# A change to a kernel

A Trainium2 kernel in raw Bass for eight cores. Each change is traced through the code before it is run; then its result is given, and at the end why.

## The inputs

From the reference program:

~~~python
kernel_name = 'mk_seq_postln_d2_jaxref_1024_09e852'
~~~

The reference program's inputs, by name, type and shape, before any split over the cores:

~~~text
L0_attn_x: float32 [8, 2048, 1024]
L0_attn_wq: float32 [1024, 256]
L0_attn_bq: float32 [256]
L0_attn_wqc: float32 [256, 896]
L0_attn_bqc: float32 [896]
L0_attn_wqr: float32 [1024, 128]
L0_attn_bqr: float32 [128]
L0_attn_wkv: float32 [1024, 256]
L0_attn_bkv: float32 [256]
L0_attn_wkr: float32 [1024, 128]
L0_attn_bkr: float32 [128]
L0_attn_wkc: float32 [256, 896]
L0_attn_bkc: float32 [896]
L0_attn_wv: float32 [256, 1024]
L0_attn_bv: float32 [1024]
L0_attn_wo: float32 [1024, 1024]
L0_attn_bo: float32 [1024]
L0_ffn_Wg: float32 [1024, 32]
L0_ffn_W1: float32 [32, 1024, 512]
L0_ffn_W2: float32 [32, 512, 1024]
L0_ffn_W3: float32 [32, 1024, 512]
L0_ffn_Ws1: float32 [1024, 1024]
L0_ffn_Ws2: float32 [1024, 1024]
L0_ffn_Ws3: float32 [1024, 1024]
L1_attn_wq: float32 [64, 1024]
L1_attn_wk: float32 [64, 1024]
L1_attn_wv: float32 [64, 1024]
L1_attn_wo: float32 [1024, 64]
L1_ffn_w_gate: int32 [3072, 1024]
L1_ffn_w_up: int32 [3072, 1024]
L1_ffn_w_down: int32 [1024, 3072]
~~~

## The kernel

This version passes the check below. Parts that the changes do not touch are left out, as marked.

~~~python
import math
import numpy as np
import ml_dtypes
import concourse.bass as bass
import concourse.mybir as mybir
from concourse.bass import IndirectOffsetOnAxis
from concourse.bass_utils import run_bass_kernel_spmd
F32 = mybir.dt.float32
BF16 = mybir.dt.bfloat16
I32 = mybir.dt.int32
U32 = mybir.dt.uint32
U8 = mybir.dt.uint8
# ... lines 13 to 15 left out
S = 2048
# ... lines 17 to 27 left out
for _c, _dd in UNITS:
    FIRST.append(FIRST[-1] + 4 * (_c + 1))
NSTEP = FIRST[-1]
STEP = []
for _u, (_c, _dd) in enumerate(UNITS):
    for _kb in range(4 * (_c + 1)):
        STEP.append((_u, _c, _dd, _kb))
MASKED = [0]
for _u, _c, _dd, _kb in STEP:
    MASKED.append(MASKED[-1] + (_kb >= 4 * _c))
# ... lines 38 to 40 left out
for _p in range(NSTEP // 2):
    SUMMED.append(SUMMED[-1] + (_p not in PAIR_LAST))
# ... lines 43 to 46 left out
AFTER = {q: p for p, q in enumerate(BEFORE) if q is not None}
# ... lines 48 to 51 left out
HSLOT = {u: i % 2 for i, u in enumerate(SWI)}
BANK = {"b0": 0, "b1": 1, "b2": 2, "b3": 3, "b4": 4, "b5": 5, "f6": 6, "f7": 7,
# ... lines 54 to 61 left out
def loads(p):
    if source(p)[0] in ("sh", "direct"):
        return [("wd", p, i) for i in range(6)]
    return [("wl", p)]
# ... lines 66 to 73 left out
def outproj_items(tt):
    out = []
    for hf in range(2):
        out += [([("op", tt, hf, i)], i == 3) for i in range(4)]
        out[-1][0].append(("oe", tt, hf))
# ... lines 79 to 84 left out
def norm_one(c):
    ta, tb, tc, td = [4 * c + i for i in range(4)]
    op = {tt: outproj_items(tt) for tt in (ta, tb, tc, td)}
    rt = {tt: router_items(tt) for tt in (ta, tb, tc, td)}
    for i in range(3):
        op[tc][i][0].append(("L1", ta, i))
        rt[ta][2 * i][0].append(("L1", tc, i))
    op[tc][5][0].append(("L2", ta))
    op[tc][6][0].append(("L3", ta))
    op[td][2][0].append(("L2", tb))
    op[td][4][0].append(("L3", tb))
    for late, tt in ((tb, tc), (tc, td)):
        rt[late][4][0].append(("L2", tt))
        rt[late][5][0].append(("L3", tt))
    if c:
        op[tb][0][0].insert(0, ("R2", c - 1))
        op[tb][4][0].insert(0, ("R3", c - 1))
        op[tb][6][0].append(("pl", 8 * c - 8))
        op[tb][7][0].append(("pl", 8 * c - 7))
        op[tb] = op[tb][:4] + [([("RX", c - 1), ("pf", c - 1)], True), ([], True)] + op[tb][4:] + slot_table(c - 1)
    out = op[ta] + op[tb] + op[tc] + op[td] + rt[ta] + rt[tb] + rt[tc] + rt[td]
    if c == 2:
        out += [([("R2", c)], True), ([], True), ([], True), ([("RX", c), ("pf", c)], True), ([], True)]
        out += [([("R3", c)], True), ([], True), ([("pl", 8 * c), ("pl", 8 * c + 1)], True)] + slot_table(c)
    return out
def slot_table(c):
    out = [([("hot", 8 * c + i)] + ([("pl", 8 * c + i + 2)] if i < 6 else []), False) for i in range(7)]
    return out + [([("hot", 8 * c + 7), ("tb", c)], True)]
def attention_steps(seq):
# ... lines 114 to 134 stand in the diff
    for c in range(NCH):
        e = FIRST[8 * c + 8]
        put(e + 2, ("SE", c), ("EV", 8 * c + 7))
        if c < 3:
            for i in range(4):
                put(e + 3 + (i if c else i // 2), ("RQ", c, i))
            put(e + (7 if c else 5), ("HL", c))
    queue, held, spread = [], False, []
    for g in range(NSTEP + 3):
        if g < NSTEP:
            seq.append(("S", g))
        if g >= 4 and g % 2 == 0:
            seq += [("X", g - 4), ("X", g - 3), ("SM", (g - 4) // 2)]
        seq += fixed.get(g, [])
        for c in range(3):
            if g == FIRST[8 * c + 8] + (10 if c else 8):
                spread = [("BC", c, dd) for dd in range(8)]
        if spread and not held:
            it = spread.pop(0)
            seq += [it, ("NO",) + it[1:]]
            if not spread:
                queue += norm_one(it[1])
        elif g % 2 or spread:
            for items, closed in queue[:2]:
                seq += items
                held = not closed
# ... lines 161 to 163 left out
def tail_steps(seq):
    def flat(slots):
        return [it for items, closed in slots for it in items]
    def gu(c, m):
        return [("gu", SH0, c, m)]
    def up(c, m):
        return [("up", SH0, c, m)]
    def dn(c, m):
        return [("dn", SH0, c, 2 * m), ("dn", SH0, c, 2 * m + 1)]
    def rows(tt):
        return [("tp", tt, 0, 0), ("tp", tt, 0, 1), ("te", tt, 0), ("tp", tt, 1, 0), ("tp", tt, 1, 1), ("te", tt, 1),
                ("xt", tt)]
    def logits(tt):
        return [("rt", tt, 0), ("rt", tt, 1), ("rl", tt)]
    def fold(tt):
        return [("rm", tt), ("re", tt)]
    seq += [("lt", c) for c in range(3)]
    seq += [("RQ", 3, i) for i in range(4)] + [("HL", 3)] + gu(0, 0) + gu(0, 1)
    for dd in range(8):
        seq += [("BC", 3, dd), ("NO", 3, dd)]
        if dd % 2:
            seq += [("ly3", 12 + dd // 2)]
        if dd == 4:
            seq += up(0, 0)
    seq += up(0, 1) + gu(0, 2) + [("cast", 14)] + loads(1)
# ... lines 189 to 195 stand in the diff
    seq += [("R2", 3)] + gu(2, 0) + [("RX", 3), ("pf", 3)] + up(2, 0) + gu(2, 1) + [("R3", 3)]
    seq += [("pl", 24), ("pl", 25)] + up(2, 1) + gu(2, 2)
    for j in range(24, 32):
        seq += [("hot", j)] + ([("pl", j + 2)] if j < 30 else [])
        if j == 25:
            seq += up(2, 2) + gu(2, 3)
        if j == 27:
            seq += up(2, 3) + dn(1, 1)
        if j == 29:
            seq += dn(1, 2) + dn(1, 3)
# ... lines 206 to 212 stand in the diff
def expert_steps(seq):
    late = loads(AFTER[0])
    for e in range(EXP):
        for m in range(4):
            seq.append(("eg", e, m))
            if e and m < 3:
                seq += [("ed", e - 1, 2 * m), ("ed", e - 1, 2 * m + 1), ("sc", 3 * (e - 1) + m)]
            if e + 1 < EXP and m < 3:
                b = 3 * (e + 1) + m
                seq.append(("tr", b))
                if b + NXG < NBLK:
                    seq.append(("gt", b + NXG))
            if e and m == 2:
                late += loads(AFTER[e]) if e in AFTER and AFTER[e] < FF0 else []
                if e == 27:
                    seq += [("lx2", c) for c in range(3)]
            take = 1 + m % 2
            seq += late[:take]
            late = late[take:]
    return late
def combine_steps(seq, late):
    for c in range(NCH):
        for m in range(4):
            seq.append(("gu", SH1, c, m))
            if c == 0:
# ... lines 238 to 241 left out
            else:
# ... lines 243 to 245 left out
                if (c, m) == (1, 1):
                    seq += late + loads(AFTER[31])
                if (c, m) == (2, 0):
                    seq += loads(AFTER[32])
    for tt in range(12, 16):
        combine_tile(seq, tt)
    seq += loads(AFTER[SH1])
    seq += [("Q", 0), ("M2b", 15), ("t2", 14), ("kv", 13), ("kv", 14), ("t2", 15), ("Q", 1), ("My", 15),
            ("kv", 15), ("en",), ("Q", 2), ("LM", 0), ("LM", 1), ("Q", 3)]
def combine_tile(seq, tt):
    for hf in range(2):
        seq.append(("dc", tt, hf))
    if tt + NYR < 16:
        seq.append(("yl", tt + NYR))
    seq.append(("M2a", tt))
    if tt >= 1:
        seq.append(("M2b", tt - 1))
    if tt >= 2:
        seq.append(("t2", tt - 2))
    if tt >= 3:
        seq.append(("kv", tt - 3))
def last_steps(seq):
# ... lines 268 to 271 left out
    for tt in range(4):
# ... lines 273 to 276 left out
    for i, (p, c) in enumerate(FFN_UNITS):
        for m in range(4):
            seq.append(("gu", p, c, m))
            tt = 4 * c + 4 + m
            if p == FF0 and c < 3:
                if m >= 2:
                    seq.append(("t3", tt - 2))
                seq += out(tt)
                if m:
                    seq.append(("N2b", tt - 1))
            if p == FF0 + 1 and c < 3:
                seq += [[("N2b", 4 * c + 7), ("t3", 4 * c + 6)], [("t3", 4 * c + 7)], [], []][m]
            if i:
                q, b = FFN_UNITS[i - 1]
                seq += [("dn", q, b, 2 * m), ("dn", q, b, 2 * m + 1)]
                if q == NPASS - 1:
                    seq.append(("Za", 4 * b + m))
                    if 4 * b + m:
                        seq.append(("Zb", 4 * b + m - 1))
                if m == 3 and b == 3 and q in AFTER:
                    seq += loads(AFTER[q])
    for t in range(4):
        seq += [("dn", NPASS - 1, 3, 2 * t), ("dn", NPASS - 1, 3, 2 * t + 1), ("Za", 12 + t), ("Zb", 11 + t)]
    seq.append(("Zb", 15))
def build_sequence():
    seq = []
    for c in range(NCH):
        seq += [("A", c, m) for m in (4, 5)] + [("RP", c, nm) for nm in "qk"] \
            + [("A", c, m) for m in range(4)] + [("G7", c)] + ([("B", c - 2)] if c >= 2 else [])
        if c + 2 < NCH:
# ... lines 307 to 321 stand in the diff
    combine_steps(seq, late)
    last_steps(seq)
    return seq
SEQ = build_sequence()
class SelfSem:
    def __init__(self, eng, handle):
        self.eng = eng
        self.handle = handle
        self.n = 0
    def mark(self, instr):
        self.n += 1
        return instr.then_inc(self.handle, 1)
    def wait(self):
        self.eng.wait_ge(self.handle, self.n)
class Kern:
    def __init__(self):
        nc = bass.Bass("TRN2", target_bir_lowering=False, dynamic_dma_scratch_size=8192)
        self.nc = nc
        self.sems = {}
        self.filled = {}
        self.taken = {}
        self.done = {}
        d = {}
        def din(name, shape, dt=F32):
            d[name] = nc.dram_tensor(name, shape, dt, kind="ExternalInput").ap()
        def dmid(name, shape, dt):
# ... lines 348 to 370 left out
        def sb(name, shape, dt):
            return nc.alloc_sbuf_tensor(name, shape, dt).ap()
        self.psum = nc.alloc_psum_tensor("psum", [128, 4096], F32).ap()
        self.bA = sb("bA_s", [128, 6], F32)
        self.bqc = sb("bqc_s", [128, 7], F32)
        self.bkc = sb("bkc_s", [128, 7], F32)
        self.tri = sb("tri_s", [128, 128], BF16)
        self.upper = sb("upper_s", [128, 128], BF16)
        self.identb = sb("identb_s", [128, 128], BF16)
        self.identf = sb("identf_s", [128, 128], F32)
        self.normsel = sb("normsel_s", [128, 64], BF16)
        self.sumsel = sb("sumsel_s", [128, 60], BF16)
        self.pairsel = sb("pairsel_s", [128, 64], BF16)
        self.diagsel = sb("diagsel_s", [128, 8], F32)
        self.iota = sb("iota_s", [128, 128], F32)
        self.number = sb("number_s", [128, 64], F32)
        self.wg = sb("wg_s", [128, 256], F32)
        self.foldsel = sb("foldsel_s", [128, 32], F32)
        self.negmb = sb("negmb", [128, 32], F32)
        self.nr = sb("nr", [128, 8], F32)
        self.diag = sb("diag", [128, 8], F32)
        self.mhalf = sb("mhalf", [128, 1], F32)
        self.st = sb("st", [128, 4 * 24], F32)
        self.lgc = sb("lgc", [128, 128], F32)
        self.m8 = sb("m8", [128, 32], F32)
        self.ix8 = sb("ix8", [128, 32], U32)
        self.ixf = sb("ixf", [128, 16], F32)
        self.t4 = sb("t4", [128, 16], F32)
        self.se = sb("se", [128, 4], F32)
        self.pos = sb("pos", [128, 16], F32)
        self.jj = sb("jj", [128, 16], F32)
        self.lane = sb("lane", [128, 16], F32)
        self.blk = sb("blk", [128, 16], F32)
# ... lines 404 to 410 stand in the diff
        return self.scr[:, off:off + elems * size].bitcast(dt)
    def memory(self):
        f = lambda off, n: self.at(off, n, F32)
        h = lambda off, n: self.at(off, n, BF16)
        self.y = f(0, 16 * 1024).rearrange("p (t d) -> p t d", t=16)
        self.wA = h(0, 6 * 1024).rearrange("p (m k n) -> p m k n", m=6, k=8)
        self.wc = {"k": h(12288, 1792).rearrange("p (k n) -> p k n", k=2),
# ... lines 418 to 425 stand in the diff
        self.k = h(98304, 32 * 512).rearrange("p (c d n) -> p c d n", c=4, d=8)
        self.v = h(131072, 128 * 128).rearrange("p (t d n) -> p t d n", t=16, d=8)
        self.wo = h(163840, 8192).rearrange("p (k n) -> p k n", k=8)
        self.sq = h(163840, 16 * 512).rearrange("p (i n) -> p i n", i=16)
        self.cos = [f(180224 + 4096 * i, 512) for i in range(2)]
        self.sin = [f(182272 + 4096 * i, 512) for i in range(2)]
        self.rot = {"q": f(188416, 512), "k": f(190464, 512)}
        self.rope = {"q": f(192512, 512), "k": f(194560, 512)}
        self.E = [h(180224 + 2048 * i, 1024).rearrange("p (i n) -> p i n", i=2) for i in range(NE)]
        self.xb = [h(o, 1024) for o in (190464, 206848)]
        self.hot = [f(190464 + 1024 * i, 256).rearrange("p (s n) -> p s n", s=2) for i in range(2)]
        self.val = [f(192512 + 1536 * i, 384).rearrange("p (s w b) -> p s w b", s=2, w=2) for i in range(2)]
        self.xtf = [f(o, 1024).rearrange("p (k n) -> p k n", k=8) for o in (192512, 90112)]
        self.sub = f(192512, 128)
        self.oh = h(193024, 512)
        self.tmp = f(194048, 512)
        self.xtb = [h(o, 1024).rearrange("p (k n) -> p k n", k=8) for o in (196608, 208896)]
        self.bo_f = f(196608, 1024)[64:65, :]
        self.biassel = h(203776, 128)[64:128, :]
        self.lgt = f(198656, 128)
        self.mtot = f(199168, 32)
        self.bo2 = h(200704, 1024)[64:128, :]
        self.ones = f(202752, 128)
        self.rec = f(203776, 512)[0:64, :]
        self.hl = h(205824, 512)
        self.xT = h(98304, 16 * 1024).rearrange("p (t k n) -> p t k n", t=16, k=8)
# ... lines 452 to 469 left out
        self.kv = h(94208, 2048).rearrange("p (t n) -> p t n", t=16)
# ... lines 471 to 476 left out
    def bank(self, slot, n=1):
        b = BANK[slot]
        return self.psum[:, b * 512:(b + n) * 512]
    def take(self, slot, key):
        n = self.taken.get(slot, 0)
        self.taken[slot] = n + 1
        self.filled[key] = (slot, n + 1)
        return n, self["free_" + slot], self["full_" + slot]
    def use(self, key):
        slot, n = self.filled[key]
        return self["full_" + slot], n, self["free_" + slot], slot
    def stats(self, tt):
        return self.st[:, (tt % 4) * 24:(tt % 4) * 24 + 24]
def pass_end(p):
    if SH0 < p < SH1:
        return ("ed", p - 1, 5)
    return ("dc", 15, 1) if p == SH1 else ("dn", p, 3, 7)
def fslot(i):
    return "f6" if i % 2 == 0 else "f7"
def xtf(K, tt):
    return K.xtf[tt % 2 if tt >= 12 else 0]
def filler(tt, i):
    return "f7" if tt < 12 else fslot(i)
def wait_pass(K, eng, p):
    if BEFORE[p] is not None:
        full, n, free, slot = K.use(pass_end(BEFORE[p]))
        eng.wait_ge(full, n)
    elif p == 1:
        eng.wait_ge(K["ctx"], NSTEP)
    elif p == 2:
        eng.wait_ge(K["ctx"], NSTEP)
        full, n, free, slot = K.use(("op", 15, 1))
        eng.wait_ge(full, n)
    elif p == 3:
# ... lines 511 to 522 stand in the diff
    for k in range(8):
        if order == 0 and k % 4 == 0:
            t.wait_ge(K["xt%d_%d" % (c % 2, k // 4)], 16 * (c // 2 + 1))
        mm = t.matmul(K.bank(slot), K.wA[:, m, k, :], x[:, k, :], start=(k == 0), stop=(k == 7))
    mm.then_inc(full, 1)
def pe_value(K, t, c, j):
    tt, hf = j // 2, j % 2
    if c == 0 and j == 0:
        t.wait_ge(K["wv"], 16)
# ... lines 532 to 543 stand in the diff
    nm, m = ("k", i) if i < 7 else ("q", i - 7)
    if c == 0 and i == 0:
        t.wait_ge(K["wkc"], 16)
    if c == 0 and i == 7:
        t.wait_ge(K["wqc"], 16)
# ... lines 549 to 559 stand in the diff
    mm.then_inc(full, 1)
def pe_norms(K, t, c, w, h):
    slot = "f7" if c == 3 else fslot(w)
    if h == 0:
        n, free, full = K.take(slot, ("N", c, w))
        if c == 0 and w == 0:
            t.wait_ge(K["const"], 16 * 14)
        if n:
            t.wait_ge(free, n)
    t.wait_ge(K["sq" + "qk"[w]], 8 * c + 4 * h + 4)
    for j in range(4):
        mm = t.matmul(K.bank(slot)[32 * j:32 * j + 32, :], K.normsel[:, 32 * h:32 * h + 32],
                      K.sq[:, 8 * w + 4 * h + j, :], start=(h == 0), stop=(h == 1))
    if h == 1:
        mm.then_inc(K["full_" + slot], 1)
def pe_bound(K, t, c):
    n, free, full = K.take("f7", ("B", c))
    t.wait_ge(free, n)
    t.wait_ge(K["diag"], c + 1)
# ... lines 579 to 587 stand in the diff
    j = max(kb - 4 * c, 0)
    ps = K.psum[:, (g % 2) * 1024:(g % 2 + 1) * 1024].rearrange("p (i n) -> p i n", i=2)
    for i in range(2):
        po = 64 * i
        mm = t.matmul(ps[:, i, 128 * j:512],
                      K.k[po:po + 64, kb // 4, dd, (kb % 4) * 128:(kb % 4 + 1) * 128],
                      K.q[po:po + 64, c, dd, 128 * j:512], start=True, stop=True)
    mm.then_inc(K["score"], 1)
def pe_context(K, t, g):
    u, c, dd, kb = STEP[g]
    nkb = 4 * (c + 1)
    if kb >= 4 * c:
# ... lines 600 to 607 stand in the diff
        mm = t.matmul(ps[64 * i:64 * i + 64, 128 * j:512], K.v[:, kb, dd, 64 * i:64 * i + 64],
                      K.E[g % NE][:, i, 128 * j:512], start=(kb == 0), stop=(kb == nkb - 1))
    mm.then_inc(K["ctx"], 1)
def pe_sums(K, t, pair):
    u, c, dd, kb = STEP[2 * pair]
    if dd == 0 and kb == 0:
        n, free, full = K.take("f6", ("SM", c))
        t.wait_ge(free, n)
    sel = K.sumsel[:, 28 - 4 * dd:60 - 4 * dd]
    for odd in (1, 0):
        j = max(kb + odd - 4 * c, 0)
        for i in range(2):
            row = 64 * odd + 32 * i
            mm = t.matmul(K.bank("f6")[row:row + 32, 128 * j:512], sel,
                          K.E[(2 * pair + odd) % NE][:, i, 128 * j:512],
                          start=(dd == 0 and kb == 0), stop=(dd == 7 and kb + 2 == 4 * (c + 1)))
    mm.then_inc(K["full_f6" if pair in PAIR_LAST else "summed"], 1)
def pe_broadcast(K, t, c, dd):
    slot = "f7" if c < 3 else fslot(dd)
    n, free, full = K.take(slot, ("BC", c, dd))
    t.wait_ge(free, n)
    t.wait_ge(K["hl"], c + 1)
    for i in range(2):
        r = 32 * i + 4 * dd
        mm = t.matmul(K.bank(slot)[64 * i:64 * i + 64, :], K.pairsel[:, r:r + 1].broadcast_to([128, 64]),
                      K.hl, start=True, stop=True)
# ... lines 634 to 642 left out
    slot = filler(tt, hf)
    if i == 0:
        n, free, full = K.take(slot, ("op", tt, hf))
# ... lines 646 to 650 left out
        mm = t.matmul(K.bank(slot), K.q[:, c, k, r * 128:(r + 1) * 128],
                      K.wo[:, k, hf * 512:(hf + 1) * 512], start=False, stop=(k == 7))
# ... lines 653 to 655 left out
    slot = filler(tt, hf)
    if i == 0:
        n, free, full = K.take(slot, ("tp", tt, hf))
# ... lines 659 to 663 left out
        mm = t.transpose(K.bank(slot)[:, j * 128:(j + 1) * 128], K.y[:, tt, k * 128:(k + 1) * 128],
                         K.identf)
    if i == 1:
        mm.then_inc(K["full_" + slot], 1)
def pe_router(K, t, tt, i):
    slot = filler(tt, tt)
    if i == 0:
        n, free, full = K.take(slot, ("rt", tt))
        t.wait_ge(free, n)
        for hf in range(2):
            f, m, evacuated, s = K.use(("tp", tt, hf))
            t.wait_ge(evacuated, m)
    for j in range(4):
        k = 4 * i + j
        mm = t.matmul(K.bank(slot)[32 * j:32 * j + 32, 0:128], K.wg[:, k * 32:(k + 1) * 32], xtf(K, tt)[:, k, :],
                      start=(i == 0), stop=(i == 1))
# ... lines 680 to 683 left out
    slot = filler(4 * c, 1)
    if i == 0:
        n, free, full = K.take(slot, ("tb", c))
# ... lines 687 to 689 left out
        mm = t.matmul(K.bank(slot)[:, 0:192], K.hot[j % 2][:, q, :], K.val[j % 2][:, q, :, :],
                      start=(i == 0 and q == 0), stop=(i == 7 and q == 1))
    mm.then_inc(K["full_" + slot if i == 7 else "placed"], 1)
def pe_router_fold(K, t, tt):
    slot = filler(tt, tt + 1)
    n, free, full = K.take(slot, ("rm", tt))
    t.wait_ge(free, n)
    f, m, evacuated, s = K.use(("rt", tt))
    t.wait_ge(evacuated, m)
    t.matmul(K.bank(slot)[:, 0:32], K.lgt, K.foldsel, start=True, stop=True).then_inc(full, 1)
def pe_prefix(K, t, c):
    slot = filler(4 * c, 0)
    n, free, full = K.take(slot, ("pf", c))
    t.wait_ge(free, n)
    t.wait_ge(K["M"], c + 1)
    ones = K.sumsel[:, 28:29].broadcast_to([128, 128])
    for r in range(4):
        o = K.bank(slot)[:, r * 32:(r + 1) * 32]
        mm = t.matmul(o, K.upper, K.M[:, r * 32:(r + 1) * 32], start=True, stop=False)
        for s in range(r):
            mm = t.matmul(o, ones, K.M[:, s * 32:(s + 1) * 32], start=False, stop=False)
        mm = t.matmul(o, ones, K.mrun, start=False, stop=True)
    mm.then_inc(full, 1)
def act_proj(K, a, c, m):
    full, n, free, slot = K.use(("A", c, m))
# ... lines 715 to 721 stand in the diff
    full, n, free, slot = K.use(("C", c, i))
    a.wait_ge(full, n)
    dst = K.k[:, c, m, :] if nm == "k" else K.q[:, c, m, :]
    b = K.bkc if nm == "k" else K.bqc
    a.activation(dst, K.bank(slot), AF.Gelu, bias=b[:, m:m + 1]).then_inc(free, 1)
def act_rope_gelu(K, a, c):
    a.wait_ge(K["roped"], 2 * c + 2)
    a.activation(K.q[:, c, 7, :], K.rope["q"], AF.Gelu).then_inc(K["g7"], 1)
    a.activation(K.k[:, c, 7, :], K.rope["k"], AF.Gelu).then_inc(K["g7"], 1)
def act_exp(K, a, g):
    u, c, dd, kb = STEP[g]
    a.wait_ge(K["score"], g + 1)
    if dd == 0 and kb == 0:
        full, n, copied, slot = K.use(("B", c))
        a.wait_ge(copied, n)
    if g >= NE:
        pair = (g - NE) // 2
        if pair in PAIR_LAST:
            full, n, copied, slot = K.use(("SM", PAIR_LAST[pair]))
            a.wait_ge(full, n)
        else:
            a.wait_ge(K["summed"], SUMMED[pair + 1])
    j = max(kb - 4 * c, 0)
    ps = K.psum[:, (g % 2) * 1024:(g % 2 + 1) * 1024].rearrange("p (i n) -> p i n", i=2)
    a.activation(K.E[g % NE][:, :, 128 * j:512], ps[:, :, 128 * j:512], AF.Exp,
# ... lines 747 to 766 left out
def dve_rope(K, v, c, nm):
    m = 4 if nm == "q" else 5
    full, n, free, slot = K.use(("A", c, m))
    if c == 0 and nm == "q":
        v.wait_ge(K["bias"], 16 * 4)
    if nm == "q":
# ... lines 773 to 776 left out
    ps, sin, r, x = K.bank(slot), K.sin[c % 2], K.rot[nm], K.rope[nm]
# ... lines 778 to 782 left out
def dve_value(K, v, c, j):
    tt, hf = 4 * c + j // 2, j % 2
    full, n, free, slot = K.use(("V", c, j))
# ... lines 786 to 789 left out
def dve_square(K, v, c, dd):
    if dd < 7:
        full, n, free, slot = K.use(("C", c, dd))
# ... lines 793 to 795 left out
    if c and dd == 0:
        full, n, free, slot = K.use(("N", c - 1, 1))
# ... lines 798 to 800 left out
def dve_norm_max(K, v, own, c, w):
    full, n, free, slot = K.use(("N", c, w))
# ... lines 803 to 812 left out
    full, n, free, slot = K.use(("B", c))
    v.wait_ge(full, n)
    v.tensor_copy(K.negmb[:, c * 8:(c + 1) * 8], K.bank(slot)[:, 0:8]).then_inc(free, 1)
def dve_mask(K, v, g):
    u, c, dd, kb = STEP[g]
    j = kb - 4 * c
# ... lines 819 to 822 left out
def dve_evac(K, v, u):
# ... lines 824 to 826 left out
        full, n, normed, slot = K.use(("BC", c - 1, dd))
        v.wait_ge(normed, n)
    v.tensor_copy(K.cx[:, dd, :], K.bank("d%d" % (4 + u % 2))).then_inc(K["cxe"], 1)
def dve_sums(K, v, c):
    full, n, free, slot = K.use(("SM", c))
# ... lines 832 to 842 left out
    full, n, free, slot = K.use(("SM", c))
# ... lines 844 to 849 left out
        full, n, free, slot = K.use(("BC", c - 1, 7))
# ... lines 851 to 854 left out
def dve_norm(K, v, c, dd):
    full, n, free, slot = K.use(("BC", c, dd))
    v.wait_ge(full, n)
    v.wait_ge(K["cxe"], 8 * c + dd + 1)
# ... lines 859 to 866 left out
def dve_outproj(K, v, tt, hf):
    full, n, free, slot = K.use(("op", tt, hf))
    if hf == 0:
        v.wait_ge(K["ly%d" % (tt // 4) if tt < 12 else "ly3_%d" % (tt - 12)], 16)
# ... lines 871 to 908 left out
    full, n, free, slot = K.use(("tp", tt, hf))
# ... lines 910 to 921 left out
        full, n, free, slot = K.use(("tp", tt, hf))
# ... lines 923 to 928 left out
        full, n, copied, slot = K.use(("tb", 2))
# ... lines 930 to 934 left out
    full, n, free, slot = K.use(("tp", tt, 1))
# ... lines 936 to 942 left out
        full, n, free, slot = K.use(("tp", tt, hf))
# ... lines 944 to 946 left out
    full, n, free, slot = K.use(("rt", tt))
# ... lines 948 to 953 left out
    full, n, free, slot = K.use(("pf", c))
# ... lines 955 to 979 left out
    v.scalar_tensor_tensor(K.lane, K.jj, -128.0, K.pos, ALU.mult, ALU.add).then_inc(K["slot"], 1)
# ... lines 981 to 999 left out
    full, n, free, slot = K.use(("tb", c))
# ... lines 1001 to 1005 left out
    prior, m, added, s = K.use(("tb", c - 1))
# ... lines 1007 to 1020 left out
    full, n, free, slot = K.use(("rm", tt))
# ... lines 1022 to 1025 left out
        full, n, free, slot = K.use(("rm", 4 * c + r))
# ... lines 1027 to 1055 left out
def pe_gate_up(K, t, p, c, m):
    s = SET[p]
    if m == 0:
# ... lines 1059 to 1066 left out
        elif p == FF0:
            for tt in (4 * c + 2, 4 * c + 3):
                full, n, evacuated, slot = K.use(("t3", tt))
                t.wait_ge(evacuated, n)
    slot = "p%d" % (m % 2)
    n, free, full = K.take(slot, ("gu", p, c, m))
# ... lines 1073 to 1082 left out
def pe_down(K, t, p, c, j):
# ... lines 1084 to 1090 left out
    slot = "d%d" % (4 + hf)
    n, free, full = K.take(slot, ("dn", p, c, j))
    if n:
        t.wait_ge(free, n)
    else:
        t.wait_ge(K["cxe"], 32)
    for k in range(4):
        mm = t.matmul(K.bank(slot), hb[:, k, r * 128:(r + 1) * 128],
                      K.w2[s][:, k, hf * 512:(hf + 1) * 512], start=(k == 0), stop=(k == 3))
# ... lines 1100 to 1108 left out
    slot = "d%d" % (4 + hf)
    n, free, full = K.take(slot, ("dc", tt, hf))
    t.wait_ge(free, n)
    for k in range(4):
        mm = t.matmul(K.bank(slot), hb[:, k, r * 128:(r + 1) * 128],
                      K.w2[s][:, k, hf * 512:(hf + 1) * 512], start=(k == 0), stop=False)
    t.wait_ge(K["yr%d" % (tt % NYR)], 16 * (tt // NYR + 1))
    for j in range(4):
        mm = t.matmul(K.bank(slot), K.identb, K.yr[tt % NYR][:, j, hf * 512:(hf + 1) * 512], start=False, stop=(j == 3))
    mm.then_inc(full, 1)
def pe_expert_gate_up(K, t, e, m):
    p = e + 1
    s = SET[p]
    if m == 0:
        t.wait_ge(K[LOADED[p][0]], LOADED[p][1])
        for b in (3 * e + 1, 3 * e + 2):
            full, n, evacuated, slot = K.use(("tr", b))
            t.wait_ge(evacuated, n)
    slot = "p%d" % (m % 2)
    n, free, full = K.take(slot, ("eg", e, m))
# ... lines 1129 to 1144 left out
    slot = "d%d" % (4 + hf)
    n, free, full = K.take(slot, ("ed", e, j))
    t.wait_ge(free, n)
    for k in range(4):
        mm = t.matmul(K.bank(slot), hb[:, k, r * 128:(r + 1) * 128],
                      K.w2[s][:, k, hf * 512:(hf + 1) * 512], start=(k == 0), stop=(k == 3))
    mm.then_inc(full, 1)
def pe_rows(K, t, b):
    slot = fslot(b)
    n, free, full = K.take(slot, ("tr", b))
# ... lines 1155 to 1157 left out
        mm = t.transpose(K.bank(slot).bitcast(BF16)[:, k * 128:(k + 1) * 128],
                         K.xg[b % NXG][:, k * 128:(k + 1) * 128], K.identb)
    mm.then_inc(full, 1)
def pe_rows_back(K, t, tt, norm):
    slot = "d%d" % (4 + tt % 2) if norm == 3 and tt < 4 else fslot(tt)
    n, free, full = K.take(slot, ("t%d" % norm, tt))
# ... lines 1164 to 1166 left out
        mm = t.transpose(K.bank(slot).bitcast(BF16)[:, k * 128:(k + 1) * 128],
                         K.xb2[tt % 2][:, k * 128:(k + 1) * 128], K.identb)
    mm.then_inc(full, 1)
def pe_keyval(K, t, tt):
    slot = fslot(tt)
    n, free, full = K.take(slot, ("kv", tt))
    t.wait_ge(free, n)
    f, m, evacuated, s = K.use(("t2", tt))
    t.wait_ge(evacuated, m)
# ... lines 1176 to 1178 left out
        mm = t.matmul(K.bank(slot)[:, 0:128], K.xT[:, tt, k, :], K.l1wkv[:, k, :],
                      start=(k == 0), stop=(k == 7))
    mm.then_inc(full, 1)
def pe_query(K, t, c):
    slot = "d%d" % (4 + c % 2)
    n, free, full = K.take(slot, ("Q", c))
    t.wait_ge(free, n)
    for tt in (4 * c + 2, 4 * c + 3):
        f, m, evacuated, s = K.use(("t2", tt))
        t.wait_ge(evacuated, m)
    o = K.bank(slot)[0:64, :].rearrange("p (t n) -> p t n", t=4)
    for k in range(8):
        mm = t.matmul(o, K.l1wq[:, k, :], K.xT[:, 4 * c:4 * c + 4, k, :], start=(k == 0), stop=(k == 7))
    mm.then_inc(full, 1)
def pe_energy(K, t):
    n, free, full = K.take("p0", ("en",))
    t.wait_ge(free, n)
    for tt in (14, 15):
        f, m, evacuated, s = K.use(("kv", tt))
        t.wait_ge(evacuated, m)
    for tt in range(16):
        mm = t.matmul(K.bank("p0")[0:64, 0:64], K.kv[:, tt, 64:128], K.kv[:, tt, 0:64],
                      start=(tt == 0), stop=(tt == 15))
    mm.then_inc(full, 1)
def pe_linear_map(K, t, hf):
    slot = fslot(hf)
    n, free, full = K.take(slot, ("LM", hf))
    t.wait_ge(free, n)
    f, m, evacuated, s = K.use(("en",))
    t.wait_ge(evacuated, m)
    t.matmul(K.bank(slot)[0:64, :], K.en, K.l1wo[:, hf * 512:(hf + 1) * 512], start=True,
             stop=True).then_inc(full, 1)
def pe_linear_out(K, t, tt, hf):
    slot = lslot(tt, hf)
    n, free, full = K.take(slot, ("ou", tt, hf))
    t.wait_ge(free, n)
    f, m, evacuated, s = K.use(("LM", hf))
    t.wait_ge(evacuated, m)
    f, m, evacuated, s = K.use(("Q", tt // 4))
    t.wait_ge(evacuated, m)
# ... lines 1219 to 1221 left out
    full, n, free, slot = K.use(("gu", p, c, m))
# ... lines 1223 to 1229 left out
    full, n, free, slot = K.use(("eg", e, m))
# ... lines 1231 to 1234 left out
    full, n, free, slot = K.use(("tr", b))
# ... lines 1236 to 1242 left out
    full, n, free, slot = K.use(("ed", e, j))
# ... lines 1244 to 1257 left out
    full, n, free, slot = K.use(("t3", tt - 2) if tt >= 2 else ("t2", tt + 14))
# ... lines 1259 to 1267 left out
    full, n, free, slot = K.use(("t%d" % norm, tt))
# ... lines 1269 to 1272 left out
    full, n, free, slot = K.use(("Q", c))
# ... lines 1274 to 1277 left out
    full, n, free, slot = K.use(("LM", 1))
# ... lines 1279 to 1288 left out
    full, n, free, slot = K.use(("gu", p, c, m))
# ... lines 1290 to 1292 left out
def dve_down(K, v, p, c, j):
    full, n, free, slot = K.use(("dn", p, c, j))
    tt, hf = 4 * c + j // 2, j % 2
# ... lines 1296 to 1302 left out
    else:
        f, m, added, s = K.use(("dn", p - 1, c, j))
# ... lines 1305 to 1314 left out
    full, n, free, slot = K.use(("eg", e, m))
# ... lines 1316 to 1322 left out
    full, n, free, slot = K.use(("ed", e, j))
# ... lines 1324 to 1332 left out
def dve_combine(K, v, tt, hf):
    full, n, free, slot = K.use(("dc", tt, hf))
    f, m, added, s = K.use(("dn", SH0, tt // 4, 2 * (tt % 4) + hf))
# ... lines 1336 to 1342 left out
    full, n, free, slot = K.use(("ou", tt, hf))
# ... lines 1344 to 1361 left out
    prior = ("t%d" % norm, tt - 2) if tt >= 2 else ("t%d" % (norm - 1), tt + 14)
    if prior in K.filled:
        full, n, free, slot = K.use(prior)
# ... lines 1365 to 1367 left out
def dve_keyval(K, v, tt):
    full, n, free, slot = K.use(("kv", tt))
    v.wait_ge(full, n)
    v.tensor_copy(K.kv[:, tt, :], K.bank(slot)[:, 0:128]).then_inc(free, 1)
def dve_energy(K, v):
    full, n, free, slot = K.use(("en",))
# ... lines 1374 to 1376 left out
    full, n, free, slot = K.use(("LM", 0))
# ... lines 1378 to 1404 left out
def tensor_program(K, t):
    for it in SEQ:
        kind, at = it[0], it[1:]
        if kind == "A":
            pe_proj(K, t, *at)
        elif kind == "V":
# ... lines 1411 to 1413 left out
        elif kind == "N":
# ... lines 1415 to 1439 left out
        elif kind == "dn":
# ... lines 1441 to 1451 left out
        elif kind == "kv":
# ... lines 1453 to 1461 left out
def scalar_program(K, a):
    for it in SEQ:
        kind, at = it[0], it[1:]
        if kind == "A" and at[1] < 4:
# ... lines 1466 to 1474 left out
        elif kind == "L2" and at[0] >= 12:
# ... lines 1476 to 1502 left out
def vector_program(K, v):
    own = SelfSem(v, K["dve"])
    v.memset(K.mrun, 0.0)
    for it in SEQ:
# ... lines 1507 to 1511 left out
        elif kind == "V":
# ... lines 1513 to 1517 left out
        elif kind == "NQ":
            dve_norm_max(K, v, own, at[0], 0)
        elif kind == "NM":
# ... lines 1521 to 1538 left out
        elif kind == "L1":
            dve_norm1_stats(K, v, own, *at)
        elif kind == "L2" and at[0] < 12:
# ... lines 1542 to 1562 left out
        elif kind == "dn":
# ... lines 1564 to 1570 left out
        elif kind in ("M2a", "N2a", "Za"):
            dve_aggregate(K, v, at[0], {"M": 2, "N": 3, "Z": 4}[kind[0]])
        elif kind == "M2b" or (kind == "N2b" and at[0] >= 4):
            dve_norm_row(K, v, at[0], 2 if kind == "M2b" else 3)
        elif kind == "kv":
# ... lines 1576 to 1589 left out
def pool_square(K, g, c, dd):
    if dd < 7:
        full, n, free, slot = K.use(("C", c, 7 + dd))
# ... lines 1593 to 1595 left out
    if c and dd == 0:
        full, n, free, slot = K.use(("N", c - 1, 0))
# ... lines 1598 to 1600 left out
def pool_bound(K, g, own, c):
    for w in range(2):
        full, n, free, slot = K.use(("N", c, w))
# ... lines 1604 to 1612 left out
        full, n, free, slot = K.use(("B", c - 1))
        g.wait_ge(full, n)
    g.tensor_scalar(K.diag, K.diagsel, nr(6), None, ALU.mult).then_inc(K["diag"], 1)
def pool_cast(K, g, k):
    if k >= 2:
        g.wait_ge(K["cast%d" % (k % 2)], 16 * (k // 2))
    if k == 14:
        g.wait_ge(K["ly3_1"], 16)
    g.dma_start(K.stage[k], K.d["wex"][STAGED[k]],
                max_dma_last_dim=4096).then_inc(K["cast%d" % (k % 2)], 16)
# ... lines 1623 to 1631 left out
        full, n, free, slot = K.use(("gu", SH0, 3, 3))
        g.wait_ge(full, n)
    g.memset(K.xg[i], 0.0).then_inc(K["xgz"], 1)
def pool_gather(K, g, b):
# ... lines 1636 to 1644 left out
        full, n, free, slot = K.use(("tr", b - NXG))
        g.wait_ge(full, n)
    g.indirect_dma_start(K.xg[b % NXG], None, K.xn1, IndirectOffsetOnAxis(K.token[:, b:b + 1], 0),
                         bounds_check=K.edge["rows"], oob_is_err=False).then_inc(K["xg%d" % (b % NXG)], 16)
def pool_scatter(K, g, b):
    for hf in range(2):
        full, n, evacuated, slot = K.use(("ed", b // 3, 2 * (b % 3) + hf))
        g.wait_ge(evacuated, n)
# ... lines 1653 to 1655 left out
def pool_weights(K, g, p, i):
    s, (kind, w) = SET[p], source(p)
    if p == SH0 and i in (0, 4):
        full, n, free, slot = K.use(("op", 7 if i == 0 else 11, 1))
# ... lines 1660 to 1662 left out
    src = K.d["wsh" if kind == "sh" else "wex"][w][:, 2048 * i:2048 * (i + 1)]
    if i < 4:
        g.dma_start(K.w13f[s][:, 2048 * i:2048 * (i + 1)], src).then_inc(K[LOADED[p][0]], 16)
    else:
        g.dma_start(K.w2f[s][:, 2048 * (i - 4):2048 * (i - 3)], src).then_inc(K[LOADED[p][3]], 16)
# ... lines 1668 to 1679 left out
def gpsimd_program(K, g):
    own = SelfSem(g, K["pool"])
    K.edge = {"rows": g.to_reg(S - 1), "pairs": g.to_reg(4 * S - 1)}
# ... lines 1683 to 1692 left out
    for it in SEQ:
        kind, at = it[0], it[1:]
        if kind == "lx":
            full, n, free, slot = K.use(("A", at[0] - 2, 3))
# ... lines 1697 to 1702 left out
        elif kind == "NM":
            pool_bound(K, g, own, *at)
        elif kind == "lwo":
            for w in range(2):
                full, n, free, slot = K.use(("N", 3, w))
                g.wait_ge(full, n)
            g.dma_start(K.wo, K.d["wo"].rearrange("p (k n) -> p k n", k=8)).then_inc(K["wo"], 16)
        elif kind == "cast":
            pool_cast(K, g, *at)
        elif kind == "gt":
# ... lines 1713 to 1721 left out
        elif kind in ("M2a", "N2a", "Za"):
            pool_rstd(K, g, own, at[0], {"M": 2, "N": 3, "Z": 4}[kind[0]])
def sync_rope_tables(K, s, c):
    s.dma_start(K.cos[c % 2], K.d["ropecos"][:, c * 512:(c + 1) * 512]).then_inc(K["cs%d" % (c % 2)], 16)
    s.dma_start(K.sin[c % 2], K.d["ropesin"][:, c * 512:(c + 1) * 512]).then_inc(K["cs%d" % (c % 2)], 16)
def sync_constants(K, s):
    d = K.d
    for i in range(2):
        s.wait_ge(K["xt0_%d" % i], 16)
    s.dma_start(K.normsel, d["normsel"]).then_inc(K["const"], 16)
    s.dma_start(K.ones, d["ones"]).then_inc(K["const"], 16)
    s.dma_start(K.diagsel, d["diagsel"]).then_inc(K["const"], 16)
    s.dma_start(K.sumsel, d["sumsel"]).then_inc(K["const"], 16)
    s.dma_start(K.pairsel, d["pairsel"]).then_inc(K["const"], 16)
    s.dma_start(K.tri, d["tri"]).then_inc(K["const"], 16)
    s.dma_start(K.upper, d["upper"]).then_inc(K["const"], 16)
    s.dma_start(K.identb, d["identb"]).then_inc(K["const"], 16)
    s.dma_start(K.identf, d["identf"]).then_inc(K["const"], 16)
    s.dma_start(K.iota, d["iota"]).then_inc(K["const"], 16)
    s.dma_start(K.number, d["number"]).then_inc(K["const"], 16)
    s.dma_start(K.wg, d["wg"]).then_inc(K["const"], 16)
    s.dma_start(K.biassel, d["biassel"]).then_inc(K["const"], 16)
    s.dma_start(K.foldsel, d["foldsel"]).then_inc(K["const"], 16)
    sync_rope_tables(K, s, 1)
    s.dma_start(K.bo_f, d["bo"]).then_inc(K["bo"], 16)
def sync_rows_in(K, s, c):
# ... lines 1748 to 1753 stand in the diff
    s.dma_start(K.y[:, 4 * c:4 * c + 4, :],
                K.d["xr"].rearrange("(t p) d -> p t d", p=128)[:, 4 * c:4 * c + 4, :]).then_inc(
                    K["ly%d" % c], 16)
def sync_last_rows_in(K, s, tt):
    full, n, normed, slot = K.use(("BC", 3, 2 * (tt - 12) + 1))
    s.wait_ge(normed, n)
    full, n, normed, slot = K.use(("BC", 3, 2 * (tt - 12)))
    s.wait_ge(normed, n)
    s.dma_start(K.y[:, tt, :], K.d["xr"][tt * 128:(tt + 1) * 128, :]).then_inc(K["ly3_%d" % (tt - 12)], 16)
def sync_weights(K, s, p):
    wait_pass(K, s, p)
    k = STAGED.index(p - 1)
    s.wait_ge(K["cast%d" % (k % 2)], 16 * (k // 2 + 1))
    s.dma_start(K.w13f[SET[p]], K.stage[k][:, 0:8192]).then_inc(K[LOADED[p][0]], 16)
    s.dma_start(K.w2f[SET[p]], K.stage[k][:, 8192:12288]).then_inc(K[LOADED[p][3]], 16)
def sync_tokens(K, s, c, again):
    if not again:
        s.wait_ge(K["score"], FIRST[31] + 4 * (c + 1))
        for i in range(2):
            s.wait_ge(K["x1s%d" % i], 16 * (2 * c + 2))
    elif c < 3:
        full, n, free, slot = K.use(("ed", 26, 5))
        s.wait_ge(full, n)
    else:
        for i in range(NOG):
# ... lines 1779 to 1786 left out
        full, n, free, slot = K.use(("dc", tt - NYR, 1))
# ... lines 1788 to 1790 left out
def sync_program(K, s):
# ... lines 1792 to 1798 left out
    for it in SEQ:
# ... lines 1800 to 1803 left out
        elif kind == "ly":
# ... lines 1805 to 1807 left out
        elif kind == "L2":
# ... lines 1809 to 1832 left out
    K = Kern()
# ... lines 1834 to 1852 left out
def prep_shared(inputs):
    f = np.float32
    bf = ml_dtypes.bfloat16
    a = {nm: np.asarray(inputs["L0_attn_" + nm], f) for nm in
# ... lines 1857 to 1891 left out
    w = {nm: np.asarray(inputs["L0_ffn_" + nm], f) for nm in ("Wg", "W1", "W2", "W3", "Ws1", "Ws2", "Ws3")}
# ... lines 1893 to 1898 left out
    gate, up = (np.asarray(inputs["L1_ffn_w_" + nm]).T for nm in ("gate", "up"))
# ... lines 1900 to 1902 left out
    l1 = {nm: np.asarray(inputs["L1_attn_" + nm], f).T for nm in ("wq", "wk", "wv", "wo")}
# ... lines 1904 to 1907 left out
def kernel(**inputs):
    x = np.asarray(inputs["L0_attn_x"], np.float32)
    shared = prep_shared(inputs)
    K = build_program()
    in_maps = []
    for c in range(8):
# ... lines 1914 to 1917 left out
        in_maps.append(m)
    res = run_bass_kernel_spmd(K.nc, in_maps, core_ids=list(range(8)))
    return np.stack([np.asarray(r["y_out"]) for r in res.results], axis=0)
~~~

## The check

Each version is built for the chip and then run in the instruction-level simulator with its race detector on. The run must end, and the outputs must be finite and agree with the reference within bounds. A version can fail by a data race, a semaphore race, a deadlock, NaN or inf, wrong values, a read of memory that it has not written, or a refusal by the build. The simulator fills memory that was never written with NaN and refuses most reads of bytes that still belong to an earlier tile.

## Change 1, to the kernel above

~~~diff
--- before.py
+++ after.py
@@ -114,21 +114,20 @@
     fixed = {}
     def put(g, *items):
         fixed.setdefault(g, []).extend(items)
-    put(12, *[("N", 3, 0, h) for h in range(2)], ("NQ", 3))
-    put(14, *[("N", 3, 1, h) for h in range(2)])
-    put(15, ("NM", 3))
+    for k in range(24):
+        put(1 + 3 * k // 2, ("V", 1 + k // 8, k % 8))
+    put(9, *[("N", 3, 0, h) for h in range(2)], ("NQ", 3))
+    put(12, *[("N", 3, 1, h) for h in range(2)], ("NM", 3))
     put(3, ("B", 2))
-    put(18, ("lwo",))
+    put(13, ("lwo",), ("cast", 2))
     put(24, ("B", 3))
-    put(19, ("cast", 2))
-    put(22, ("cast", 3))
-    for k in range(4, 10):
-        put(46 + 25 * (k - 4), ("cast", k))
+    put(40, ("ly", 1), ("ly", 2))
+    for k in range(3, 11):
+        put(20 + 20 * (k - 3), ("cast", k))
     put(188, *[("wd", SH0, i) for i in range(4)])
-    for k in range(10, 13):
-        put(206 + 25 * (k - 10), ("cast", k))
+    for k in range(11, 14):
+        put(200 + 22 * (k - 11), ("cast", k))
     put(270, ("wd", SH0, 4), ("wd", SH0, 5))
-    put(288, ("cast", 13))
     for u in range(31):
         if u % 8 != 7:
             put(FIRST[u + 1] + 2, ("EV", u))
@@ -189,7 +188,7 @@
     seq += flat(outproj_items(12)) + up(0, 2) + gu(0, 3) + flat(outproj_items(13))
     seq += [("L1", 12, i) for i in range(3)] + up(0, 3) + gu(1, 0)
     seq += flat(outproj_items(14)) + [("L3", 12), ("L2", 12), ("L3", 13)] + dn(0, 0) + flat(outproj_items(15))
-    seq += loads(2) + rows(12) + [("L2", 13)] + dn(0, 1) + rows(13) + [("L1", 14, i) for i in range(3)]
+    seq += loads(2) + [("cast", 15)] + rows(12) + [("L2", 13)] + dn(0, 1) + rows(13) + [("L1", 14, i) for i in range(3)]
     seq += up(1, 0) + gu(1, 1) + logits(12) + [("L3", 14), ("L2", 14)] + dn(0, 2) + fold(12) + logits(13)
     seq += [("L3", 15)] + up(1, 1) + dn(0, 3) + fold(13) + rows(14) + [("L2", 15)] + gu(1, 2) + rows(15)
     seq += logits(14) + up(1, 2) + gu(1, 3) + fold(14) + logits(15) + up(1, 3) + dn(1, 0) + fold(15)
@@ -206,7 +205,7 @@
     seq += [("tb", 3)] + [("gt", b) for b in range(4)] + loads(3)
     for m in range(4):
         seq += gu(3, m) + up(3, m) + dn(2, m)
-    seq += [("gt", 4), ("gt", 5), ("cast", 15)]
+    seq += [("gt", 4), ("gt", 5)]
     seq += dn(3, 0) + dn(3, 1) + dn(3, 2) + dn(3, 3)
     for b in range(3):
         seq += [("tr", b), ("gt", b + NXG)]
@@ -307,15 +306,13 @@
             seq.append(("lx", c + 2))
         if c == 1:
             seq += [("cast", 0), ("cast", 1)]
-        for j in range(8):
-            seq.append(("V", c, j))
-            if c and j % 2:
-                seq.append(("N", c - 1, j // 4, j // 2 % 2))
-        if c:
-            seq += [("NQ", c - 1), ("NM", c - 1)]
+        if c == 0:
+            seq += [("V", 0, j) for j in range(8)]
+        else:
+            seq += [("N", c - 1, w, h) for w in range(2) for h in range(2)] + [("NQ", c - 1), ("NM", c - 1)]
         for i in range(14):
             seq.append(("C", c, i))
-    seq += [("ly", 0), ("ly", 1), ("ly", 2)]
+    seq += [("ly", 0)]
     attention_steps(seq)
     tail_steps(seq)
     late = expert_steps(seq)
@@ -404,7 +401,7 @@
         self.wt = sb("wt", [128, 16], F32)
         self.M = sb("M", [128, 128], BF16)
         self.mrun = sb("mrun", [128, 32], BF16)
-        self.scr = sb("scratch", [128, 210944], U8)
+        self.scr = sb("scratch", [128, 212992], U8)
         self.memory()
     def at(self, off, elems, dt):
         size = 2 if dt == BF16 else 4
@@ -418,8 +415,10 @@
                    "q": h(15872, 1792).rearrange("p (k n) -> p k n", k=2)}
         self.wv = h(19456, 2048).rearrange("p (k n) -> p k n", k=2)
         self.xt = [h(23552 + 8192 * i, 4096).rearrange("p (k n) -> p k n", k=8) for i in range(2)]
-        self.lat = {"kv": h(39936, 1024).rearrange("p (k n) -> p k n", k=2),
-                    "q": h(41984, 1024).rearrange("p (k n) -> p k n", k=2)}
+        self.lat = {("kv", c): h(o, 1024).rearrange("p (k n) -> p k n", k=2)
+                    for c, o in enumerate((39936, 206848, 208896, 210944))}
+        for c in range(4):
+            self.lat["q", c] = h(41984, 1024).rearrange("p (k n) -> p k n", k=2)
         self.bv_b = f(44032, 1024)
         self.cx = f(49152, 8 * 512).rearrange("p (d n) -> p d n", d=8)
         self.q = h(65536, 32 * 512).rearrange("p (c d n) -> p c d n", c=4, d=8)
@@ -511,12 +510,14 @@
         eng.wait_ge(K["score"], NSTEP)
         full, n, free, slot = K.use(("gu", SH0, 2, 3))
         eng.wait_ge(full, n)
+def p_slot(c, i):
+    return "b%d" % ((i if c == 0 else 28 + 20 * (c - 1) + (i if i < 6 else i - 8)) % 6)
 def pe_proj(K, t, c, m):
     x = K.xt[c % 2]
     if c == 0:
         t.wait_ge(K["wA%d" % m], 16)
     order = (m - 4) % 6
-    slot = "b%d" % ((28 * c + order) % 6)
+    slot = p_slot(c, order)
     n, free, full = K.take(slot, ("A", c, m))
     if n:
         t.wait_ge(free, n)
@@ -532,12 +533,12 @@
     if j == 0:
         full, n, evacuated, slot = K.use(("A", c, 1))
         t.wait_ge(evacuated, n)
-    slot = "b%d" % ((28 * c + 6 + j) % 6)
+    slot = p_slot(0, 6 + j) if c == 0 else "f7"
     n, free, full = K.take(slot, ("V", c, j))
     if n:
         t.wait_ge(free, n)
     for k in range(2):
-        mm = t.matmul(K.bank(slot), K.lat["kv"][:, k, tt * 128:(tt + 1) * 128],
+        mm = t.matmul(K.bank(slot), K.lat["kv", c][:, k, tt * 128:(tt + 1) * 128],
                       K.wv[:, k, hf * 512:(hf + 1) * 512], start=(k == 0), stop=(k == 1))
     mm.then_inc(full, 1)
 def pe_content(K, t, c, i):
@@ -549,11 +550,11 @@
     if i == 7:
         full, n, evacuated, slot = K.use(("A", c, 3))
         t.wait_ge(evacuated, n)
-    slot = "b%d" % ((28 * c + 14 + i) % 6)
+    slot = p_slot(c, 14 + i)
     n, free, full = K.take(slot, ("C", c, i))
     if n:
         t.wait_ge(free, n)
-    src = K.lat["kv"] if nm == "k" else K.lat["q"]
+    src = K.lat["kv" if nm == "k" else "q", c]
     for k in range(2):
         mm = t.matmul(K.bank(slot), K.wc[nm][:, k, m * 128:(m + 1) * 128], src[:, k, :],
                       start=(k == 0), stop=(k == 1))
@@ -579,9 +580,10 @@
     t.matmul(K.bank("f7")[:, 0:8], K.ones, K.diag, start=True, stop=True).then_inc(full, 1)
 def pe_score(K, t, g):
     u, c, dd, kb = STEP[g]
+    if g < 2:
+        for b in (2 * g, 2 * g + 1):
+            t.wait_ge(K["free_b%d" % b], K.taken["b%d" % b])
     if g == 0:
-        for b in range(6):
-            t.wait_ge(K["free_b%d" % b], K.taken["b%d" % b])
         t.wait_ge(K["g7"], 8)
     if g >= 2:
         t.wait_ge(K["exp"], g - 1)
@@ -600,8 +602,11 @@
         t.wait_ge(K["msk"], MASKED[g + 1])
     else:
         t.wait_ge(K["exp"], g + 1)
-    if kb == 0 and u >= 2:
-        t.wait_ge(K["cxe"], u - 1)
+    if kb == 0:
+        if u < 2:
+            t.wait_ge(K["free_b%d" % (4 + u)], K.taken["b%d" % (4 + u)])
+        else:
+            t.wait_ge(K["cxe"], u - 1)
     j = max(kb - 4 * c, 0)
     ps = K.bank("d%d" % (4 + u % 2))
     for i in range(2):
@@ -715,7 +720,7 @@
     a.wait_ge(full, n)
     if c == 0 and m == 0:
         a.wait_ge(K["bias"], 16 * 4)
-    a.activation(K.lat["kv" if m < 2 else "q"][:, m % 2, :], K.bank(slot), AF.Gelu,
+    a.activation(K.lat["kv" if m < 2 else "q", c][:, m % 2, :], K.bank(slot), AF.Gelu,
                  bias=K.bA[:, m:m + 1]).then_inc(free, 1)
 def act_content(K, a, c, i):
     nm, m = ("k", i) if i < 7 else ("q", i - 7)
@@ -1748,6 +1753,7 @@
     if c == 0:
         full, n, free, slot = K.use(("C", 3, 13))
         s.wait_ge(full, n)
+    if c == 1:
         for j in (6, 7):
             full, n, evacuated, slot = K.use(("V", 3, j))
             s.wait_ge(evacuated, n)
~~~

### Trace

1. Hunks in order.
- `attention_steps`: V for chunks 1 to 3 moves to g = 1 + 3k//2. N(3), NM(3), `lwo`, casts and `ly` 1, 2 shift.
- `tail_steps`, two hunks: `cast 15` moves earlier.
- `build_sequence`: for c >= 1, N(c-1), NQ, NM now stand directly before C(c,·), with no V between. Only `ly 0` stays there.
- `scr` grows to 212992. `lat` becomes keyed by (kind, chunk): kv at 39936, 206848, 208896, 210944; q still one buffer.
- `p_slot` is new: 28 slots for chunk 0, then 20 per chunk over b0 to b5. V of c >= 1 uses f7.
- `pe_score` and `pe_context`: the six bank waits are split. `act_proj` takes the new `lat` key. `sync_rows_in`: the V(3) wait moves to c == 1.

2. Space. The printed small tensors run from `bA` 24, `bqc` 28, `bkc` 28 through `wt` 64, `M` 256, `mrun` 64, and sum to 5820 bytes. With 212992 that is 218812. 224 KiB less the 8192 of `dynamic_dma_scratch_size` is 221184, leaving 2372. Padding of the few odd sizes costs far less, so it fits.

3. New addresses. `lat["kv",1]` starts at 206848, exactly where `hl` (205824 + 1024) ends. It shares bytes with `xb[1]`, and `lat["kv",2]` shares bytes with `xtb[1]`. Do those get written before V(1), V(2) have read? They belong to norm work queued after BC(0), at g >= 40, behind `op` matmuls. V(2) ends at g = 24. The Trainium skill's TensorE page states that MATMULs start and complete in program order, so an `op` completion covers the V reads. Other views in lines 452 to 469 are left out.

4. f7 traffic in attention. V falls on g = 1, 2, 4, 5, 7, 8, 10, 11, 13, ..., 35, never on a multiple of 3. B(2) is at 3, N(3,0) at 9, N(3,1) at 12, B(3) at 24. Neither accumulating N pair is split, since both halves stand in one `put`. Each take waits for the previous free, and each evacuation comes earlier in SEQ than the next take. BC(0) starts at g = 40, after V(3,7) at 35. No cycle appears.

5. Is `K.v` ready for the context matmuls? Chunk 1 first reads kb = 4 at step 36. V(2,0) at g = 13 takes f7 and thereby waits for V(1,7)'s evacuation. V(2) is covered by V(3,0), and V(3) by BC(0), long before step 204. Chunk 0's V slots are retaken by later b takes. Ordered.

6. The split bank waits. Step 0 writes banks 0 and 1, step 1 banks 2 and 3; contexts u = 0, 1 write banks 4 and 5. The last six b takes are C(3,8) to C(3,13), at indices 82 to 87, giving banks 4, 5, 0, 1, 2, 3. Banks 4 and 5 hold q of chunk 3, which the score matmuls read only much later, after `t.wait_ge(K["free_b%d" % (4 + u)], ...)`. The bank conflict question closes there.

7. The `ly` loads. `ly 0` covers bytes 0 to 16383 (`wA`, `wc`) after C(3,13) full. `ly 1` and `ly 2` cover `wv`, `xt`, `lat` and `bv_b`. `ly 1` waits for V(3,6) and V(3,7) evacuated, and `ly 2` follows it in the same sequencer's stream. Both keys are filled by g = 35 < 40.

8. Casts and `lwo`. `lwo` at 13 waits for N(3,0), N(3,1) full, which are taken at 9 and 12. Casts still appear in the order 0 to 15, each waiting for cast k-2, so the counts remain unambiguous.

9. Now the removed V block before C(c). It carried a wait: in `pe_value`, `if j == 0:` use `("A", c, 1)` and `t.wait_ge(evacuated, n)`. That wait told the PE that ACT had written `lat` kv. For c = 0, V(0,0) still precedes C(0,0). For c = 1 the PE now runs A(1,4), A(1,5), A(1,0..3), N(0,·), C(1,0), while V(1,0) comes only at g = 1 of attention. Does `pe_content` wait itself? Its lines hold `wkc` and `wqc` waits for c == 0, and at `i == 7` a wait on `("A", c, 3)`. For i = 0 and c = 1 nothing remains except the slot's free.

10. Does the slot's free supply the order? C(1,0) uses `p_slot(1, 14)`: 28 + 6 = 34, bank 4. The previous taker of b4 is index 28, order 0, which is A(1,4), evacuated by `dve_rope`. C(1,1) is index 35, b5, previous A(1,5), again VectorE. C(1,2) is index 36, b0, previous index 30, A(1,0): the first wait on ACT's evacuation of m = 0. C(1,3) on b1 is the first that waits for A(1,1).

So C(1,0) reads `K.lat["kv", 1][:, 0, :]` and `[:, 1, :]` with no wait on either ACT write; C(1,1) likewise, and C(1,2) lacks the second.

11. Could another wait imply it? N(0,·) waits on `sq` counts 4 and 8, which are squares of chunk 0. Those depend on chunk 0's content and G7, and both precede A(1,0) in ACT's stream. The f6/f7 takes concern norms, freed from chunk 0 data. B(c-2) waits on `diag` from NM(c-2), earlier still. The rope evacuation of A(1,4) follows A(1,4)'s own full; lines 773 to 776 are left out, but the rope comes from A(c,4), ahead of m = 0. The wait at i = 7 comes too late. A(1,0) full orders PE before ACT, not ACT's write before the PE read.

12. What shows first? In time, A(1,2), A(1,3) and sixteen norm matmuls run between A(1,1) and C(1,0), so ACT's write has probably landed and the values may well be right. The missing edge does not depend on timing: an ACT write and a PE read of the same SBUF bytes are unordered. The overview page states that engines run in parallel and synchronize only through semaphores. The same gap repeats for c = 2 and c = 3.

13. Weighing. Space, f7 order, `K.v`, bank waits and `ly` close on printed lines. The unordered read of `lat["kv", c]` by C(c,0), c >= 1, is present on every schedule and is met first at c = 1. A read of unwritten bytes is possible only if ACT is late. The forecast is a data race between `act_proj` of A(1,0)/A(1,1) and `pe_content` of C(1,0).

Verdict before the run: it fails with a data race (chance of passing: 6 in 100).

### Result

The version failed with a data race.

~~~text
RaceCondition: Single-core race (core 0)
READ(scratch) without proper synchronization with prior op WRITE(scratch) which is Activation instruction #21, but this READ is only synchronized with Activation instructions through #20.
Prior Instruction I-16998 : ACT Activation out=[dt.bfloat16@scratch_set+103424:[[106496, 128], [1, 512]]] in=[dt.float32@psum_set:[[4096, 128], [1, 512]], dt.float32@bA_s_set:[[6, 128], [1, 1]], 1, 0] func=ActivationFunctionType.Gelu  update:S[free_b0]++1
Current Instruction I-251 :  PE Matmult out=[dt.float32@psum_set+2048:[[4096, 128], [1, 512]]] in=[dt.bfloat16@scratch_set+103424:[[106496, 128], [1, 512]], dt.bfloat16@scratch_set+6144:[[106496, 128], [1, 128]]] start_tensor_calc=True stop_tensor_calc=False tile_size=(128, 128) tile_position=(0, 0) 
~~~

## Trying a fix

Steps 9 and 10: offset 103424, doubled, is 206848, `lat["kv", 1]`; Activation #21, releasing `free_b0`, is A(1,0). The matmul, PSUM +2048 and weights +6144, is C(1,0). It needs the evacuation wait on A(c,1), whose ACT write follows A(c,0), inside `pe_content` for every chunk.

~~~diff
--- before.py
+++ after.py
@@ -548,4 +548,7 @@
     if c == 0 and i == 7:
         t.wait_ge(K["wqc"], 16)
+    if i == 0:
+        full, n, evacuated, slot = K.use(("A", c, 1))
+        t.wait_ge(evacuated, n)
     if i == 7:
         full, n, evacuated, slot = K.use(("A", c, 3))
~~~

At C(c,0) the PE waits for ACT's evacuation of A(c,1), which also covers A(c,0), and the later content matmuls follow in PE order. The awaited write depends only on matmuls already issued, so no cycle arises, and no count or space total changes. The remaining risk is a second fault behind the first, in the moved casts, the f7 traffic of V, or the new `lat` addresses against left-out views. Chance of passing: 87 in 100.

The patched version passed the check.

The run confirms that the wait on A(c,1) at C(c,0) closes the reported race, and that no second fault stood behind it in the simulator; the patched version was not run on a chip. It cures the fault and keeps every part of the change. It gives up only C(c,0)'s freedom to start before ACT has evacuated A(c,1). For c = 0 the wait repeats V(0,0)'s.

## Why change 1 failed

Before the change, `pe_value` stood ahead of the content matmuls for every chunk, and its wait at `if j == 0:` put ACT's writes of the `lat` kv buffer before them. Moved into attention, it comes too late for c >= 1.

The deciding rule, that engines synchronize only through semaphores, is the overview page's. That page calls unsynced access a real hazard, so a chip could read stale bytes, though timing may often hide it (not run).

The trace in hindsight. The forecast was right. Step 9 decided it by listing the wait that left with the V block, and step 10's slot count agrees with the message.

Two side steps are false. Step 3: "V(2) ends at g = 24"; V(2,7) is k = 15, put at 1 + 45//2 = 23. Step 7: "`ly 0` covers bytes 0 to 16383 (`wA`, `wc`)"; `wc["q"]` runs from 15872 to 19455, so its last 3072 bytes fall to `ly 1`. Step 7's next sentence, that `ly 1` and `ly 2` cover `lat`, holds only for the buffers at 39936 and 41984: the two loads end at byte 49151, below the three new kv buffers. None of this touches the fault.

The result settles that the build accepts the space. The patched version's pass supports the conclusions of steps 3 to 8 in the simulator only. Step 3 partly rested on left-out views, step 11 on left-out rope lines.

To carry over. When a block of work is moved later in one engine's instruction order, list the waits inside it and check whether instructions that used to follow it read the same buffers relying on those waits.
